# A change to a kernel

A Trainium2 kernel in raw Bass. Each change is traced through the code before it is run; then its result is given, and at the end why.

## The inputs

The reference program's inputs, by name, type and shape:

~~~text
L0_attn_x: float32 [2, 2048, 256]
L0_attn_W1_q: float32 [512, 64]
L0_attn_W2_q: float32 [512, 64]
L0_attn_W1_k: float32 [256, 64]
L0_attn_W2_k: float32 [256, 64]
L0_attn_W_v: float32 [256, 256]
L0_attn_b_v: float32 [256]
L0_attn_W_o: float32 [256, 256]
L0_attn_b_o: float32 [256]
L0_ffn_gate_w: float32 [16, 256]
L0_ffn_gate_b: float32 [16]
L0_ffn_We1: float32 [16, 256, 128]
L0_ffn_be1: float32 [16, 128]
L0_ffn_We2: float32 [16, 128, 256]
L0_ffn_be2: float32 [16, 256]
L0_ffn_We3: float32 [16, 256, 128]
L0_ffn_be3: float32 [16, 128]
L0_ffn_ws1: float32 [256, 256]
L0_ffn_bs1: float32 [256]
L0_ffn_ws2: float32 [256, 256]
L0_ffn_bs2: float32 [256]
L0_ffn_ws3: float32 [256, 256]
L0_ffn_bs3: float32 [256]
~~~

## The kernel

This version passes the check below. Parts that the changes do not touch are left out, as marked.

~~~python
from collections import namedtuple
from contextlib import ExitStack
import concourse.bass as bass
from concourse import mybir
FP32 = mybir.dt.float32
FP16 = mybir.dt.float16
BF16 = mybir.dt.bfloat16
I32 = mybir.dt.int32
ALU = mybir.AluOpType
ACT = mybir.ActivationFunctionType
AX = mybir.AxisListType.X
P = 128
BATCH, T, D = 2, 2048, 256
DC = D // P
TILES = BATCH * T // P
BT = 4
BLOCKS = TILES // BT
BW = BT * P
EPS = 1e-5
E, G, TOPK, INTER = 16, 4, 2, 128
SHARED = 2 * INTER
ROUND = 4
LATE = 2
EARLY = BLOCKS - LATE
STRIP_RING, STRIP_WIDE = 8, 3
SLOT_TILES = -(-((TOPK * TILES * P + E * (P - 1)) // P) // (2 * ROUND)) * 2 * ROUND
FIRST_TURNS = (TOPK * TILES * P + E * (P - 1)) // P
# ... lines 28 to 36 left out
KT = T // P
SCALE = 6.0 ** -0.5
HT, HB, HP = KT, KT // BT, KT * TOPK
HALF_TURNS = (TOPK * HT * P + E * (P - 1)) // P
# ... lines 41 to 50 left out
    sb = lambda name, shape: ctx.enter_context(nc.sbuf_tensor(name, shape, FP32, side="right"))
    core.heads = sb("heads", [P, QC, QW])
    core.below, core.sums = sb("below", [P, QW]), sb("sums", [P, QW])
    core.w_o = sb("attend_w_o", [P, GROUPS // 2, D])
    core.wide = sb("wide", [P, STRIP_RING * STRIP_WIDE, QW])
# ... lines 56 to 60 left out
    core.tokens = part(BLOCKS * DC * BW).rearrange("p (n c w) -> p n c w", n=BLOCKS, c=DC)
    core.ws13 = part(DC * 2 * SHARED).rearrange("p (c f) -> p c f", c=DC)
    core.ws2 = part(SHARED // P * D).rearrange("p (c d) -> p c d", d=D)
    core.s_silu = part(2 * 2 * BW).rearrange("p (q f n) -> p q f n", q=2, f=2)
    core.s_prod = core.heads[:].rearrange("p (q f) n -> p q f n", q=2)
def setup(nc, core, ctx):
    sb = lambda name, shape, dt=FP32: ctx.enter_context(nc.sbuf_tensor(name, shape, dt))
    core.x = sb("x_res", [P, TILES, D])
    core.parts = sb("parts", [P, TILES, 6])
    core.ident = sb("ident", [P, P])
    core.ident16 = sb("ident16", [P, P], FP16)
    core.before = sb("before", [P, P], BF16)
    core.ones = sb("ones", [P, P], BF16)
    core.falling = sb("falling", [P, E])
    core.zero, core.one = sb("zero", [P, 1]), sb("one", [P, 1])
    core.lower4 = sb("lower4", [P, G, G])
    core.full_tiles = sb("full_tiles", [P, TILES])
    core.tile_id = sb("tile_id", [P, SLOT_TILES])
    core.tile_id16 = sb("tile_id16", [P, SLOT_TILES], BF16)
    core.row_id = sb("row_id", [P, P], BF16)
    core.part_id, core.part_one = sb("part_id", [P, 1]), sb("part_one", [P, 1])
    core.tile_of_pair = sb("tile_of_pair", [P, TILES * TOPK], BF16)
    core.slots = sb("slots", [P, TILES, TOPK], I32)
    core.shared_bias = sb("shared_bias", [P, 2 * SHARED // P])
    core.weight = sb("weight", [P, TOPK, TILES])
    core.banks = ctx.enter_context(nc.psum_tensor("banks", [P, 8, 512], FP32))
    core.bank = [core.banks[:, i, :] for i in range(8)]
def fill_constants(pool, core, filled):
# ... lines 89 to 109 left out
    pool.iota(core.tile_of_pair[:], [[1, TILES], [0, TOPK]], base=0, channel_multiplier=0, allow_small_or_imprecise_dtypes=True)
    pool.iota(core.tile_id[:], [[1, SLOT_TILES]], base=0, channel_multiplier=0, allow_small_or_imprecise_dtypes=True).then_inc(filled, 1)
def bn_stats(dve, core, i):
    for j in range(BT):
        t = bass.ds(i * BT + j, 1)
        last = dve.bn_stats(core.parts[:, t, :], core.x[:, t, :].rearrange("p o d -> p (o d)"))
    return last
def sum_half(dve, core, s, half, step, ready):
    some = slice(half * TILES // 2, (half + 1) * TILES // 2)
    parts, mean, gap, var = core.parts[:, some, :], s.mean[:, some], s.gap[:, some], s.var[:, some]
    dve.tensor_tensor(mean, parts[:, :, 1], parts[:, :, 4], ALU.add)
    dve.tensor_tensor(gap, parts[:, :, 1], parts[:, :, 4], ALU.subtract)
    step(dve.tensor_tensor(var, parts[:, :, 2], parts[:, :, 5], ALU.add))
# ... lines 123 to 126 left out
class Statistics:
    STEPS = 3
    def __init__(self, x, sb, sem):
        self.eps = sb("eps", [P, 1])
        self.x, self.sem = x, sem
        self.parts, self.mean, self.gap = sb("parts", [P, 2, BT, 6]), sb("mean", [P, 2, BT]), sb("gap", [P, 2, BT])
        self.var, self.root, self.rstd = sb("var", [P, 2, BT]), sb("root", [P, 2, BT]), sb("rstd", [P, 2, BT])
# ... lines 134 to 157 stand in the diff
    def invert(self, dve, n, q):
        sem = self.sem
        dve.wait_ge(sem.root_ready, n + 1)
        dve.reciprocal(self.rstd[:, q], self.root[:, q]).then_inc(sem.inverse_ready, 1)
        dve.wait_ge(sem.inverse_ready, n + 1)
        dve.scalar_tensor_tensor(self.shift[:, q], self.mean[:, q], -0.5, self.rstd[:, q], ALU.mult, ALU.mult).then_inc(sem.rstd_ready, 1)
    def normalize(self, act, n, q, stage):
        act.wait_ge(self.sem.rstd_ready, n + 1)
        for j in range(BT):
            last = act.activation(stage[:, j, :], self.tile(n * BT + j), ACT.Identity, scale=self.rstd[:, q, j:j + 1], bias=self.shift[:, q, j:j + 1])
        last.then_inc(self.sem.staged, 1)
# ... lines 169 to 184 left out
def has_block(n, lag):
    return not isinstance(n, int) or 0 <= n - lag < BLOCKS
def after(n, first):
    return not isinstance(n, int) or n >= first
def ffn(nc, core, w, x_dram, xn_rows, y_slots, tag):
    ctx = ExitStack()
    with ctx:
        sb = lambda name, shape, dt=FP32: ctx.enter_context(nc.sbuf_tensor(f"{tag}_{name}", shape, dt))
        x, bank = core.x, core.bank
# ... lines 194 to 206 left out
        PAIRS = TILES * TOPK
# ... lines 208 to 231 left out
        slots, weight = core.slots, core.weight
# ... lines 233 to 236 left out
        hint = sb("hint", [P, 1])
        assigned = sb("assigned", [P, TILES * E], BF16)
        sem = semaphores(nc, tag, "filled half_ready gate_loaded shared_loaded experts_loaded "
                         "stat_step var_ready root_ready rstd_ready shift_ready gate_turned gate_ready staged act_staged stage_stored turned "
# ... lines 241 to 250 left out
        def wait_staged(eng, n):
            if n in ACT_BLOCKS:
                eng.wait_ge(sem.act_staged, ACT_BLOCKS.index(n) + 1)
            else:
                eng.wait_ge(sem.staged, sum(m not in ACT_BLOCKS for m in range(n)) + 1)
        stored_in = lambda j: 16 * ((FIRST_TURNS - j + ROUND - 1) // ROUND)
        def tile(buf, t):
            return buf[:, bass.ds(t, 1), :].rearrange("p o d -> p (o d)")
# ... lines 259 to 267 left out
        def runs(n, lag):
            return not isinstance(n, int) or 0 <= n - lag < FIRST_TURNS
        @block.sync
        def _(sp):
# ... lines 272 to 296 left out
            def store_rows(n, j, r):
                sp.wait_ge(sem.y_ready, n + 1)
                sp.dma_start(y_slots[bass.ds(n * P, P), :], y_rows[:, j, :]).then_inc(row_stored[j], 16)
# ... lines 300 to 303 left out
        def _(pe):
# ... lines 305 to 324 left out
            def keep_busy(times):
                for _ in range(times):
                    pe.matmul(bank[7][:, :], core.ones[:], core.ones[:, 0:1].to_broadcast([P, BW]), start=True, stop=True)
            pe.wait_ge(sem.filled, 1)
            keep_busy(42)
            pe.wait_ge(sem.filled, 2)
            for n in range(BLOCKS):
# ... lines 332 to 340 left out
                if n in (1, 2):
                    keep_busy(4)
# ... lines 343 to 359 left out
            def shared_down(i):
                pe.wait_ge(sem.prod_ready, i + 1)
                for j in range(BT):
                    if j % 2 == 0:
                        if i == 0:
                            pe.wait_ge(sem.logits_kept, j // 2 + 1)
                        else:
                            pe.wait_ge(sem.z_added, 2 * (i - 1) + j // 2 + 1)
                    for c in range(SHARED // P):
                        last = pe.matmul(bank[4 + j // 2][:, j % 2 * D:(j % 2 + 1) * D], s_prod[:, i % 2, c, j * P:(j + 1) * P],
                                         ws2[:, c, :], start=(c == 0), stop=(c == SHARED // P - 1))
                    if j % 2:
                        last.then_inc(sem.down_ready, 1)
# ... lines 373 to 376 left out
            shared_down(0)
# ... lines 378 to 382 left out
            shared_down(1)
            for i in range(3, EARLY - 1):
                shared_up(i)
                shared_down(i - 1)
# ... lines 387 to 389 left out
            shared_down(EARLY - 2)
# ... lines 391 to 396 left out
            shared_down(EARLY - 1)
            pe.wait_ge(sem.silu_ready, 2 * EARLY)
            pe.wait_ge(sem.prod_ready, EARLY)
            def emit(n, j, r):
                if runs(n, 0):
                    pe.wait_ge(row_loaded[j], 16 * r + 16)
                    if after(n, 2):
# ... lines 404 to 407 left out
                if runs(n, 1):
# ... lines 409 to 411 left out
                    if after(n, 3):
# ... lines 413 to 419 left out
                if runs(n, 3):
# ... lines 421 to 423 left out
                    if after(n, 5):
                        pe.wait_ge(sem.y_ready, n - 4)
                    else:
# ... lines 427 to 432 stand in the diff
                act.wait_ge(sem.turned, n + 1)
                for c in range(DC):
                    act.activation(xnt[:, n, c, :], bank[DC * (n % 2) + c][:, :], ACT.Copy).then_inc(sem.xnt_ready, 1)
# ... lines 436 to 443 left out
            def take_root(half):
                some = slice(half * TILES // 2, (half + 1) * TILES // 2)
                act.wait_ge(sem.var_ready, half + 1)
                act.activation(s.root[:, some], s.var[:, some], ACT.Sqrt).then_inc(sem.root_ready, 1)
# ... lines 448 to 479 left out
            act.activation(hint[:], s.root[:, 0:1], ACT.Exp)
# ... lines 481 to 499 left out
            def emit(n, j, r):
                if runs(n, 0):
                    expert = act.value_load(expert_of[0:1, bass.ds(n, 1)], min_val=0, max_val=E - 1)
                    if after(n, ROUND):
                        act.wait_ge(sem.prod_done, n - ROUND + 1)
                    act.activation(w_up[:, j, :], w_all[:, bass.ds(expert, 1), 0:UP].rearrange("p o f -> p (o f)"), ACT.Copy
                                   ).then_inc(sem.up_kept, 1)
                    act.wait_ge(sem.rows_turned, n + 1)
                    if after(n, 2):
                        act.wait_ge(sem.up_done, n - 1)
                    act.activation(rows_t[:, j % 2, :], bank[j % 2][:, 0:D], ACT.Copy).then_inc(sem.rows_kept, 1)
                if runs(n, 1):
# ... lines 512 to 514 left out
                    if after(n, 3):
# ... lines 516 to 519 left out
        def _(pool):
            fill_constants(pool, core, sem.filled)
            pool.wait_ge(sem.gate_loaded, 16 * 7)
            half_tiles = PAIRS // TOPK // 2
            for half in range(2):
                pool.iota(value_of[:, half * PAIRS // 2:(half + 1) * PAIRS // 2], [[P, half_tiles], [0, TOPK]],
# ... lines 526 to 529 left out
            def bring(n):
                if n >= ROUND:
                    pool.wait_ge(sem.rows_turned, n - ROUND + 1)
                pool.indirect_dma_start(out=rows_in[:, n % ROUND, :], out_offset=None, in_=xn_rows,
                                        in_offset=bass.IndirectOffsetOnAxis(ap=token_of[:, n:n + 1], axis=0)
# ... lines 535 to 540 left out
        def _(dve):
# ... lines 542 to 548 left out
            def take_parts(i):
                dve.wait_ge(x_loaded[i], 16)
                return bn_stats(dve, core, i)
# ... lines 552 to 556 left out
            def normalize(n):
# ... lines 558 to 560 left out
                last.then_inc(sem.staged, 1)
# ... lines 562 to 584 left out
            def multiply(i):
                if i >= 2:
                    dve.wait_ge(sem.down_ready, 2 * (i - 1))
                for f in range(2):
                    dve.wait_ge(sem.silu_ready, 2 * i + f + 1)
                    dve.wait_ge(sem.up_ready, 4 * i + f + 3)
                    last = dve.scalar_tensor_tensor(s_prod[:, i % 2, f, :], bank[2 + f][:, :], bs[:, 2 + f:3 + f], s_silu[:, i % 2, f, :],
                                                    ALU.add, ALU.mult)
                last.then_inc(sem.prod_ready, 1)
            def add_shared(i):
                for j in range(2):
                    dve.wait_ge(sem.down_ready, 2 * i + j + 1)
                    pair = x[:, i * BT + 2 * j:i * BT + 2 * j + 2, :].rearrange("p n d -> p (n d)")
                    dve.scalar_tensor_tensor(pair, bank[4 + j][:, :], 0.5, pair, ALU.mult, ALU.add).then_inc(sem.z_added, 1)
# ... lines 599 to 736 left out
            def emit(n, j, r):
                if runs(n, 0):
# ... lines 739 to 741 left out
                    dve.tensor_copy(w_down[:, j, :], w_all[:, bass.ds(expert, 1), UP:].rearrange("p o f -> p (o f)")).then_inc(sem.down_kept, 1)
# ... lines 743 to 768 left out
def halves(nc, core, tag, ctx):
    sb = lambda name, shape, dt=FP32: ctx.enter_context(nc.sbuf_tensor(f"{tag}_{name}", shape, dt))
# ... lines 771 to 783 left out
    s.mean, s.gap, s.var, s.rstd, s.minus_half, s.hint = part(HT), part(HT), part(HT), part(HT), part(1), part(1)
# ... lines 785 to 801 left out
    s.sem = semaphores(nc, tag, "gate_loaded bias_loaded shared_loaded gate_turned gate_kept logits_made stat_step var_ready rstd_ready staged turned kept bs2_added logits_kept logits_turned "
# ... lines 803 to 805 left out
class Routing:
    def __init__(self, core, s):
        self.core, self.s, self.steps, self.stat_steps = core, s, 0, 0
# ... lines 809 to 825 left out
    def tiles(self, half):
        return slice(half * HT, (half + 1) * HT)
    def statistics(self, dve, first, tiles):
        s, parts, step = self.s, self.core.parts[:, first:first + tiles, :], self.stat_step
# ... lines 830 to 847 left out
    def normalize(self, dve, n):
# ... lines 849 to 857 left out
        last.then_inc(s.sem.staged, 1)
# ... lines 859 to 908 left out
    def weigh(self, dve, half):
        s, weight = self.s, self.core.weight[:, :, self.tiles(half)]
# ... lines 911 to 925 left out
        s, core, step, spread, rows = self.s, self.core, self.step, self.spread, self.rows
# ... lines 927 to 960 left out
    def mark_tiles(self, dve, first=0, pairs=HP):
        s, core, some = self.s, self.core, slice(first, first + pairs)
# ... lines 963 to 965 left out
    def mark_of_pairs(self, dve, first=0, pairs=HP):
        s, core, some = self.s, self.core, slice(first, first + pairs)
        of_pair = core.tile_of_pair[:, some].rearrange("p (q o) -> p q o", o=1).to_broadcast([P, pairs, HS])
        self.step(dve, dve.tensor_tensor(s.tile_hot[:, some, 1, :], s.tile_hot[:, some, 0, :], of_pair, ALU.mult))
    def scale_tiles(self, dve, first=0, pairs=HP):
# ... lines 971 to 975 left out
    def name_experts(self, dve, half):
        s, core = self.s, self.core
# ... lines 978 to 981 left out
        dve.tensor_copy(core.slots[:, self.tiles(half), :].rearrange("p t k -> p (t k)"), s.slots_f).then_inc(s.sem.slots_ready, 1)
# ... lines 983 to 1004 left out
def attention(nc, core, w, tag, y_slots, xn_rows, second, routing, second_w, y_halves, out, far):
# ... lines 1006 to 1008 left out
    with ExitStack() as ctx:
        made, rest = lines(nc, core, w, f"{tag}_lines", ctx, y_slots, q_dram, k_dram, v_dram, second)
        lines_sem, v_stored, _ = made.semaphores
        weighed, load_first, ends = attend(nc, core, w, f"{tag}_attend", ctx, lines_sem, rest, v_stored, q_dram, k_dram, v_dram,
# ... lines 1013 to 1015 left out
        last = ffn_by_halves(nc, core, ctx, second, routing, ends, made.semaphores[2], second_w, xn_rows, y_halves, "last", out)
# ... lines 1017 to 1044 left out
def lines(nc, core, w, tag, ctx, y_slots, q_dram, k_dram, v_dram, lent):
    sb = lambda name, shape, dt=FP32: ctx.enter_context(nc.sbuf_tensor(f"{tag}_{name}", shape, dt))
    x, bank = core.x, core.bank
    w_now = sb("w_now", [P, DC, 2 * D])
    w_prev = sb("w_prev", [P, DC, P])
    w_o, b_o = sb("w_o", [P, DC, D]), sb("b_o", [P, D])
# ... lines 1051 to 1053 left out
    back = lent.region[:].rearrange("p (q j k d) -> p q j k d", q=2, j=BT, k=TOPK)
    rows_of = sb("rows_of", [P, 2, BT, TOPK], I32)
# ... lines 1056 to 1064 left out
    v_out = lent.more[:].rearrange("p (q t n) -> p q t n", q=2, t=BT)
    values = lambda q, j: v_out[:, q, j, :].rearrange("p (a n) -> p a n", a=2)[:, :, 0:H // 2 * HR].rearrange(
        "p a (h r) -> p a h r", r=HR)[:, :, :, 0:DH]
    sem = semaphores(nc, tag, "weights_loaded stat_turn pick_turn stat_step var_ready root_ready inverse_ready rstd_ready picked first_added combined filled b_wide b_projected b_ready "
# ... lines 1069 to 1075 stand in the diff
        for weight, at in heads:
            n = weight.shape[1]
            sp.dma_start(w_now[:, :, at:at + n], weight[0:D, :].rearrange("(c p) n -> p c n", p=P)).then_inc(sem.weights_loaded, 16)
        for weight, at in heads[0:2]:
            sp.dma_start(w_prev[:, :, at:at + 64], weight[D:2 * D, :].rearrange("(c p) n -> p c n", p=P)).then_inc(sem.weights_loaded, 16)
        sp.dma_start(w_o[:], w["W_o"].rearrange("(c p) n -> p c n", p=P)).then_inc(sem.weights_loaded, 16)
        sp.dma_start(b_v[:], w["b_v"].rearrange("(c p) -> p c", p=P), allow_slow_non_contiguous=True).then_inc(sem.weights_loaded, 16)
        sp.dma_start(b_o[:], over_partitions(w["b_o"], P, D)).then_inc(sem.weights_loaded, 16)
        def step(n, q, r):
            if has_block(n, 2):
                sp.wait_ge(sem.q_ready, 2 * (n - 1))
                sp.sem_inc(sem.store_turn, 1)
                sp.dma_start(q_dram[bass.ds(n - 2, 1), :, :, :].rearrange("o g p n -> p (o g) n"), q_out[:]).then_inc(sem.q_stored, 16)
                sp.wait_ge(sem.k_ready, 2 * (n - 1))
                sp.sem_inc(sem.store_turn, 1)
                sp.dma_start(k_dram[bass.ds(n - 2, 1), :, :, :].rearrange("o g p n -> p (o g) n"), k_out[:]).then_inc(sem.k_stored, 16)
            if has_block(n, 0):
                sp.wait_ge(sem.value_ready, BT * n + BT)
                for j in range(BT):
                    sp.dma_start(v_dram[bass.ds(n, 1), :, j, :, :].rearrange("o g p n -> p (o g) n"),
                                 v_out[:, q, j, 0:H * HR].rearrange("p (g n) -> p g n", g=GROUPS)).then_inc(v_stored[q], 16)
        for n in range(BLOCKS + 2):
            step(n, n % 2, n // 2)
            if n in load_first:
                load_first[n](sp)
    def gpsimd(pool):
# ... lines 1102 to 1108 stand in the diff
                for j in range(BT):
                    for k in range(TOPK):
                        pool.indirect_dma_start(out=back[:, q, j, k, :], out_offset=None, in_=y_slots,
                                                in_offset=bass.IndirectOffsetOnAxis(ap=rows_of[:, q, j, k:k + 1], axis=0)
                                                ).then_inc(fetched[q * BT + j], 16)
        block_steps(pool, step, 0)
    def add_bias(pool, b):
        pool.wait_ge(sem.b_ready, 1)
        pool.wait_ge(sem.staged, b + 1)
        part = x[:, b * BT:(b + 1) * BT, :]
        pool.tensor_tensor(part, part, b_o[:].rearrange("p (o d) -> p o d", o=1).to_broadcast([P, BT, D]), ALU.add).then_inc(sem.bo_added, 1)
    def tensor(pe):
        def shared_up(i):
            for f in range(4):
                if i > 0:
                    if f < 2:
                        pe.wait_ge(sem.late_silu, f + 1)
                    else:
                        pe.wait_ge(sem.late_prod, 1)
# ... lines 1128 to 1131 left out
        def shared_down(i):
            pe.wait_ge(sem.late_prod, i + 1)
            for j in range(BT):
                if i > 0 and j % 2 == 0:
                    pe.wait_ge(sem.late_added, j // 2 + 1)
                for c in range(SHARED // P):
                    last = pe.matmul(bank[6 + j // 2][:, j % 2 * D:(j % 2 + 1) * D], core.s_prod[:, i % 2, c, j * P:(j + 1) * P],
                                     core.ws2[:, c, :], start=(c == 0), stop=(c == SHARED // P - 1))
                if j % 2:
                    last.then_inc(sem.late_down, 1)
        def project_bias():
            pe.wait_ge(sem.b_wide, 1)
            pe.wait_ge(sem.late_added, 2 * LATE)
            for c in range(DC):
                last = pe.matmul(bank[6][:, 0:D], b_v_wide[:, c, :], w_o[:, c, :], start=(c == 0), stop=(c == DC - 1))
            last.then_inc(sem.b_projected, 1)
        shared_up(0)
        shared_up(1)
        shared_down(0)
        pe.wait_ge(sem.filled, 2)
        pe.wait_ge(sem.weights_loaded, WEIGHTS)
        def step(n, q, r):
            if has_block(n, 0):
                pe.wait_ge(sem.staged, n + 1)
                if after(n, 1):
                    pe.wait_ge(sem.xt_ready, 2 * n)
                for c in range(DC):
# ... lines 1159 to 1168 stand in the diff
                    pe.wait_ge(sem.b_ready, 1)
                for side, first, signal in ((0, 6, sem.q_turned), (1, 4, sem.k_turned)):
                    if side == 0 and after(n, 3):
                        pe.wait_ge(sem.q_ready, 2 * (n - 2))
                    if side == 1:
                        pe.wait_ge(sem.value_ready, BT * (min(n, BLOCKS) if isinstance(n, int) else n))
                        if after(n, 3):
# ... lines 1176 to 1183 left out
                        if g % 2:
                            last.then_inc(signal, 1)
            if has_block(n, 0):
                pe.wait_ge(sem.xt_ready, 2 * n + 2)
                for j in range(BT):
                    if after(n, 1):
                        pe.wait_ge(sem.value_ready, BT * (n - 1) + j + 1)
                    if j >= 2 and after(n, 2):
                        pe.wait_ge(sem.k_ready, 2 * (n - 2) + j - 1)
                    now = lambda c: xt[:, c, 1 + j * P:1 + (j + 1) * P]
                    pe.matmul(bank[2 + j], now(0), w_now[:, 0, :], start=True, stop=False)
# ... lines 1195 to 1200 stand in the diff
        pe.wait_ge(sem.feats_ready, BLOCKS)
        if pair:
            pe.wait_ge((sem.q_ready, sem.k_ready)[side], 2 * BLOCKS - 1)
        for g in (2 * pair, 2 * pair + 1):
# ... lines 1205 to 1212 left out
    def keep_last(act, part, held):
        side, pair = part // 2, part % 2
        act.wait_ge((sem.q_stored, sem.k_stored)[side], 16 * (BLOCKS - 1))
        act.wait_ge((sem.q_turned, sem.k_turned)[side], 2 * (BLOCKS - 1) + pair + 1)
        act.activation((q_out, k_out)[side][:, 2 * pair:2 * pair + 2, :].rearrange("p g n -> p (g n)"), held.bitcast(FP16), ACT.Copy
# ... lines 1218 to 1220 left out
        both = feats[:, q, 0, :, 0:4 * PL].rearrange("p n (a c) -> p n a c", a=2)
        act.activation(both[:, :, :, PL:], both[:, :, :, 0:PL], ACT.Copy)
        act.activation(feats[:, q, 1, :, 2 * PL:4 * PL], feats[:, q, 1, :, 0:2 * PL], ACT.Copy).then_inc(sem.feats_ready, 1)
    def scalar(act):
        act.activation(v_out[:].rearrange("p q t n -> p (q t n)"), core.one[:].to_broadcast([P, 2 * BT * (H * HR + 2 * DH)]), ACT.Copy
                       ).then_inc(sem.filled, 1)
        for i in range(LATE):
            for f in range(2):
# ... lines 1229 to 1234 stand in the diff
            act.wait_ge(sem.edge_ready, n + 1)
            for c in range(DC):
                act.activation(xt[:, c, 1:], bank[c], ACT.Copy).then_inc(sem.xt_ready, 1)
        def features(n):
            for buf, first, turned, stored, signal in ((q_out, 6, sem.q_turned, sem.q_stored, sem.q_ready),
                                                       (k_out, 4, sem.k_turned, sem.k_stored, sem.k_ready)):
                if after(n, 1):
# ... lines 1242 to 1246 left out
        def points_and_values(n, q, r):
            if after(n, 2):
                act.wait_ge(sem.subtracted, n - 1)
                act.wait_ge(v_stored[q], 16 * BT * r)
            for j in range(BT):
                act.wait_ge(sem.projected, BT * n + j + 1)
                act.activation(points[:, q, :, j:2 * BT:BT, :, :].rearrange("p b a h c -> p a b (h c)"),
                               bank[2 + j][:, 0:2 * P].rearrange("p (a b n) -> p a b n", a=2, b=2), ACT.Copy).then_inc(sem.points_ready, 1)
                act.activation(values(q, j), bank[2 + j][:, 2 * P:].rearrange("p (a h d) -> p a h d", a=2, d=DH), ACT.Copy
                               ).then_inc(sem.value_ready, 1)
        def step(n, q, r):
            if has_block(n, 3):
# ... lines 1259 to 1264 stand in the diff
                act.wait_ge(sem.subtracted, n - 1)
                act.activation(squares, line[:], ACT.Square).then_inc(sem.squared, 1)
            if has_block(n, 0):
                stats.take_root(act, n, q)
            if has_block(n, 2):
                act.wait_ge(sem.measured, n - 1)
                act.activation(size[:], size[:], ACT.Sqrt).then_inc(sem.size_ready, 1)
            if has_block(n, 0):
# ... lines 1273 to 1279 stand in the diff
    def vector(dve):
        dve.memset(feats, 0.0)
        dve.memset(xt[:], 0.0)
        dve.memset(stats.eps[:], EPS)
# ... lines 1284 to 1287 left out
        def multiply(i):
            for f in range(2):
                dve.wait_ge(sem.late_silu, 2 * i + f + 1)
                dve.wait_ge(sem.late_up, 4 * i + f + 3)
                last = dve.scalar_tensor_tensor(core.s_prod[:, i % 2, f, :], bank[4 + f][:, :], core.shared_bias[:, 2 + f:3 + f],
                                                core.s_silu[:, i % 2, f, :], ALU.add, ALU.mult)
            last.then_inc(sem.late_prod, 1)
        def add_shared(i):
            for j in range(2):
                dve.wait_ge(sem.late_down, 2 * i + j + 1)
                at = (EARLY + i) * BT + 2 * j
                pair = x[:, at:at + 2, :].rearrange("p n d -> p (n d)")
                dve.scalar_tensor_tensor(pair, bank[6 + j][:, :], 0.5, pair, ALU.mult, ALU.add).then_inc(sem.late_added, 1)
        multiply(0)
# ... lines 1302 to 1340 stand in the diff
                done[0] += 1
                ins.then_inc(sem.line_step, 1)
                dve.wait_ge(sem.line_step, (n - 1) * STEPS + done[0])
            return step
        def measure_lines(n, ring):
            step = stepper(n, 0)
            dve.wait_ge(sem.points_ready, BT * n)
            if after(n, 2):
                dve.wait_ge(sem.parts_ready, n - 1)
            now = points[:, ring].rearrange("p b a h c -> p b (a h) c")
            for a in range(3):
                at = (0, 3, 5)[a]
                last = dve.tensor_tensor(terms[:, :, :, at:at + 3 - a], now[:, :, :, a:a + 1].to_broadcast([P, 2, 2 * BT * H, 3 - a]),
                                         now[:, ::-1, :, a + 1:4], ALU.mult)
            step(last)
            dve.tensor_tensor(line[:], terms[:, 0], terms[:, 1], ALU.subtract).then_inc(sem.subtracted, 1)
        def split_lines(n, ring):
# ... lines 1358 to 1365 left out
            if after(n, 3):
# ... lines 1367 to 1376 left out
    return Programs(sync, tensor, scalar, gpsimd, vector, (sem, v_stored, fetched)), rest
# ... lines 1378 to 1382 left out
    units, banks = [], []
# ... lines 1384 to 1398 left out
def attend(nc, core, w, tag, ctx, lines_sem, rest, v_stored, q_dram, k_dram, v_dram, xn_rows, second, routing, second_w):
    sb = lambda name, shape, dt=FP32: ctx.enter_context(nc.sbuf_tensor(f"{tag}_{name}", shape, dt))
    x, banks = core.x, core.banks
# ... lines 1402 to 1412 left out
    sem = semaphores(nc, tag, "w_loaded mask_turn stat_turn shuffle_turn load_turn scores_ready exp_done masked pv_done sums_kept chain_step holds_ready divided heads_ready "
# ... lines 1414 to 1422 left out
    place_of = {(u, h): (b % (RING * WIDE), column) for b, parts in enumerate(score_banks) for u, h, column in parts}
    strip_of = {(u, h): b // WIDE for b, parts in enumerate(score_banks) for u, h, _ in parts}
# ... lines 1425 to 1427 left out
    held_by = [max(u for parts in score_banks[WIDE * i:WIDE * (i + 1)] for u, _, _ in parts) for i in range(N)]
# ... lines 1429 to 1470 left out
    def load_q(sp, g, m):
        i, gr = g // GROUPS * QC + m, place(g)
        sp.dma_start(q_now[:, m * QW:(m + 1) * QW],
                     q_dram[bass.ds(i, 1), bass.ds(gr, 1), :, :].rearrange("o g p n -> p (o g n)")).then_inc(q_loaded[m], 16)
    def load_kv(sp, g, m):
        i, gr = g // GROUPS * QC + m, place(g)
        sp.dma_start(k_now[:, m * QW:(m + 1) * QW],
                     k_dram[bass.ds(i, 1), bass.ds(gr, 1), :, :].rearrange("o g p n -> p (o g n)")).then_inc(kv_loaded[m], 16)
        sp.dma_start(v_now[:, m * BT:(m + 1) * BT, :],
                     v_dram[bass.ds(i, 1), bass.ds(gr, 1), :, :, :].rearrange("o g t p n -> p (o g t) n")).then_inc(kv_loaded[m], 16)
# ... lines 1481 to 1486 left out
    def load_early(sp):
        sp.wait_ge(lines_sem.q_stored, 16 * QC)
        sp.wait_ge(lines_sem.k_stored, 16 * QC)
# ... lines 1490 to 1498 left out
    load_first = {3: load_weights, QC + 2: load_early, QC + 3: load_later}
    def sync(sp):
        sp.wait_ge(lines_sem.q_stored, 16 * BLOCKS)
# ... lines 1502 to 1508 stand in the diff
        sp.dma_start(second.gate_b, over_partitions(second_w["gate_b"], P, E)).then_inc(second.sem.gate_loaded, 16)
        sp.dma_start(second.bs2, over_partitions(second_w["bs2"], P, D)).then_inc(second.sem.gate_loaded, 16)
        def store_normal(n):
            sp.wait_ge(second.sem.staged, n + 1)
# ... lines 1513 to 1522 left out
        for g in range(ALL - 1):
            for m in range(QC - 1):
                sp.wait_ge(sem.scores_ready, N * g + last_strip[last_of[m]] + 1)
                sp.sem_inc(sem.load_turn, 1)
                load_q(sp, g + 1, m)
            for m in range(QC):
                sp.wait_ge(sem.pv_done, U * g + max(u for u, (_, kt, _) in enumerate(units) if kt // BT == m) + 1)
                sp.sem_inc(sem.load_turn, 1)
# ... lines 1531 to 1538 left out
    def tensor(pe):
        def scores(g, i):
# ... lines 1541 to 1546 left out
            for j, parts in enumerate(score_banks[WIDE * i:WIDE * (i + 1)]):
                for u, h, column in parts:
# ... lines 1549 to 1553 left out
        def weigh(g, side, two, u, uses):
# ... lines 1555 to 1562 left out
            if kt == 0 and g == 0 and qc == QC - 1:
                pe.wait_ge(lines_sem.k_ready, 2 * BLOCKS)
            if kt == 0 and qc == QC - 1:
                if side == 1:
                    pe.wait_ge(sem.proj_added, projected_before(two, 0, 1) + 1)
                elif later(g):
# ... lines 1569 to 1577 left out
        def project(two, qc, half, copied, uses):
# ... lines 1579 to 1585 left out
            for j in range(2):
                at = (2 * half + j) * P
                last = pe.matmul(proj_bank(qc, half)[:, j * D:(j + 1) * D], heads[:, qc, at:at + P],
                                 w_o[:, bass.ds(two % (GROUPS // 2), 1), :].rearrange("p o d -> p (o d)"), start=True, stop=True)
            last.then_inc(sem.proj_done, 1)
        def step(g, side, two, i):
# ... lines 1592 to 1599 left out
            if (g, i) in late_at:
# ... lines 1601 to 1603 left out
                elif part == 2:
                    pe.wait_ge(lines_sem.q_ready, 2 * BLOCKS)
# ... lines 1606 to 1610 left out
        def use_rest(g, i):
# ... lines 1612 to 1620 left out
            elif (g, i) in turn_at:
                n, c = turn_at[g, i]
                pe.wait_ge(second.sem.staged, n + 1)
# ... lines 1624 to 1643 left out
        pe.wait_ge(lines_sem.xt_ready, DC * BLOCKS)
        pe.wait_ge(lines_sem.value_ready, BT * BLOCKS)
        pe.wait_ge(lines_sem.q_ready, 2 * (BLOCKS - 1))
        pe.wait_ge(lines_sem.k_ready, 2 * (BLOCKS - 1))
# ... lines 1648 to 1660 left out
    def add_last(dve, half, bank):
        dve.wait_ge(sem.proj_done, projected_before(ALL // 2 - 1, QC - 1, half) + 1)
        at = TILES - BT + 2 * half
        pair = x[:, at:at + 2, :].rearrange("p n d -> p (n d)")
        dve.tensor_tensor(pair, bank, pair, ALU.add).then_inc(sem.proj_added, 1)
# ... lines 1666 to 1689 left out
    def gpsimd(pool):
        def group(g, side, two):
            for qc, strip in blocks:
                u = last_of[qc]
                for n in range(BT):
                    at = (strip + n) % RING * WIDE
                    pool.wait_ge(sem.exp_done, N * g + strip + n + 1)
                    pool.sem_inc(sem.mask_turn, 1)
# ... lines 1698 to 1709 left out
                if u == last_of[2] and g == GATE + 1:
# ... lines 1711 to 1713 left out
                    for n in range(HB):
                        pool.wait_ge(second.sem.staged, n + 1)
# ... lines 1716 to 1719 left out
    def vector(dve):
        def chunk(g, side, two, qc):
# ... lines 1722 to 1730 left out
            dve.sem_inc(sem.shuffle_turn, 1)
# ... lines 1732 to 1744 left out
        def add_half(two, qc, half):
            batch = two // (GROUPS // 2)
            dve.wait_ge(lines_sem.bo_added, (batch + 1) * HB)
            dve.wait_ge(sem.proj_done, projected_before(two, qc, half) + 1)
            pair = x[:, bass.ds(batch * KT + qc * BT + 2 * half, 2), :].rearrange("p n d -> p (n d)")
            dve.tensor_tensor(pair, proj_bank(qc, half), pair, ALU.add).then_inc(sem.proj_added, 1)
        def add_up(two, qc):
            batch = two // (GROUPS // 2)
            if later(two):
                dve.wait_ge(sem.proj_added, projected_before(two, qc, 1) + 1)
                dve.sem_inc(sem.stat_turn, 1)
                bn_stats(dve, core, batch * QC + qc).then_inc(sem.stats_done, 1)
        def keep_tiles(n, c):
# ... lines 1758 to 1761 left out
            dve.sem_inc(second.sem.kept, 1)
        def route_first(g, qc):
# ... lines 1764 to 1783 left out
            elif g == GATE + 1 and qc == 2:
# ... lines 1785 to 1787 left out
                dve.sem_inc(second.sem.logits_kept, 1)
                routing.shift_logits(dve, 0, rest_bank(logits_turn_at[1]))
                dve.wait_ge(second.sem.shifted, 1)
                dve.sem_inc(sem.rest_kept, 1)
# ... lines 1792 to 1795 left out
            elif g == GATE + 2 and qc == 2:
# ... lines 1797 to 1800 left out
                dve.sem_inc(sem.rest_kept, 1)
# ... lines 1802 to 1845 left out
def ffn_by_halves(nc, core, ctx, s, routing, ends, fetched, w, xn_rows, y_halves, tag, out):
    sb = lambda name, shape, dt=FP32: ctx.enter_context(nc.sbuf_tensor(f"{tag}_{name}", shape, dt))
    x, bank, first, before = core.x, core.bank, s.sem, ends.sem
# ... lines 1849 to 1872 left out
    sem = semaphores(nc, tag, "experts_loaded bias_turned bias_ready xnt_ready "
                     "up_ready silu_ready prod_ready down_ready z_added "
                     "rows_turned rows_kept up_kept down_kept up_done gated_ready prod_done y_done y_ready first_added combined out_stored")
# ... lines 1876 to 1891 left out
    def back(t, k):
# ... lines 1893 to 1896 left out
    def sync(sp):
# ... lines 1898 to 1912 left out
        for first_tile, end_tile in OUT_PARTS:
            sp.wait_ge(sem.combined, end_tile)
            sp.dma_start(rows[:, first_tile:end_tile, :], x[:, first_tile:end_tile, :]).then_inc(sem.out_stored, 16)
        sp.wait_ge(sem.out_stored, 16 * len(OUT_PARTS))
    def tensor(pe):
        def turn(n):
            pe.wait_ge(first.staged, n + 1)
# ... lines 1920 to 1933 left out
        def shared_down(i):
            pe.wait_ge(sem.prod_ready, i + 1)
            for j in range(BT):
                if j % 2 == 0 and i >= 1:
                    pe.wait_ge(sem.z_added, 2 * (i - 1) + j // 2 + 1)
                for c in range(SHARED // P):
                    last = pe.matmul(bank[4 + j // 2][:, j % 2 * D:(j % 2 + 1) * D], s_prod[i % 2][:, c, j * P:(j + 1) * P],
                                     ws2[:, c, :], start=(c == 0), stop=(c == SHARED // P - 1))
                if j % 2:
                    last.then_inc(sem.down_ready, 1)
# ... lines 1944 to 2094 left out
    def gpsimd(pool):
        def bring(n):
            if row_before(n) is not None:
                pool.wait_ge(sem.rows_turned, row_before(n) + 1)
            pool.indirect_dma_start(out=rows_in(n), out_offset=None, in_=xn_rows,
                                    in_offset=bass.IndirectOffsetOnAxis(ap=s.token_of[:, place_of_turn(n):place_of_turn(n) + 1], axis=0)).then_inc(row_loaded[row_place(n)], 16)
        def bring_back(t, k):
            if k == 0 and BACK_FIRST <= t < HT:
                pool.wait_ge(sem.combined, t - BACK_FIRST + 1)
            elif k == 0 and t >= HT:
                pool.wait_ge(sem.combined, t - BACK_RING + 1)
            pool.indirect_dma_start(out=back(t, k), out_offset=None, in_=y_halves[t // HT],
                                    in_offset=bass.IndirectOffsetOnAxis(ap=core.slots[:, t, k:k + 1], axis=0)).then_inc(fetch_of(t), 16)
# ... lines 2108 to 2122 left out
        for n in range(ROWS, TURNS):
# ... lines 2124 to 2128 left out
            pair = n - BACK_TURN
# ... lines 2130 to 2134 left out
        for pair in range(TURNS - BACK_TURN, HP):
# ... lines 2136 to 2143 left out
    def vector(dve):
        def add_shared(i):
            for j in range(2):
                dve.wait_ge(sem.down_ready, 2 * i + j + 1)
                pair = x[:, i * BT + 2 * j:i * BT + 2 * j + 2, :].rearrange("p n d -> p (n d)")
                dve.scalar_tensor_tensor(pair, bank[4 + j][:, :], 0.5, pair, ALU.mult, ALU.add).then_inc(sem.z_added, 1)
        def multiply(i):
            if i >= 2:
                dve.wait_ge(sem.down_ready, 2 * (i - 1))
            for f in range(2):
                dve.wait_ge(sem.silu_ready, 2 * i + f + 1)
                dve.wait_ge(sem.up_ready, 4 * i + f + 3)
                last = dve.scalar_tensor_tensor(s_prod[i % 2][:, f, :], bank[2 + f][:, :], bs[:, 2 + f:3 + f], s_silu[i % 2][:, f, :], ALU.add, ALU.mult)
            last.then_inc(sem.prod_ready, 1)
# ... lines 2158 to 2162 left out
        dve.sem_inc(before.stat_turn, 1)
        bn_stats(dve, core, BLOCKS - 1).then_inc(before.stats_done, 1)
# ... lines 2165 to 2191 left out
        def take_weights(n):
# ... lines 2193 to 2195 left out
            dve.tensor_copy(w_down[:, n % ROUND, :], w_all[:, bass.ds(expert, 1), UP:].rearrange("p o f -> p (o f)")).then_inc(sem.down_kept, 1)
# ... lines 2197 to 2210 left out
        def combine(t):
            dve.wait_ge(fetch_of(t), fetches(t))
            dve.wait_ge(sem.z_added, 2 * (t // BT) + t % BT // 2 + 1)
            dve.scalar_tensor_tensor(tile(t), back(t, 0), core.weight[:, 0, t:t + 1], tile(t), ALU.mult, ALU.add).then_inc(sem.first_added, 1)
            dve.wait_ge(sem.first_added, t + 1)
            dve.scalar_tensor_tensor(tile(t), back(t, 1), core.weight[:, 1, t:t + 1], tile(t), ALU.mult, ALU.add).then_inc(sem.combined, 1)
# ... lines 2217 to 2270 left out
BACK_TURN = HALF_TURNS + ROWS + LENT + 6
# ... lines 2272 to 2280 left out
    core = Core()
# ... lines 2282 to 2302 left out
~~~

## The check

Each version is built for the chip and then run in the instruction-level simulator with its race detector on. The run must end, and the outputs must be finite and agree with the reference within bounds. A version can fail by a data race, a semaphore race, a deadlock, NaN or inf, wrong values, a read of memory that it has not written, or a refusal by the build. The simulator fills memory that was never written with NaN and refuses most reads of bytes that still belong to an earlier tile.

## Change 1, to the kernel above

~~~diff
--- before.py
+++ after.py
@@ -134,24 +134,30 @@
         self.shift = sb("shift", [P, 2, BT])
     def tile(self, t):
         return self.x[:, bass.ds(t, 1), :].rearrange("p o d -> p (o d)")
-    def sum_up(self, dve, n, q):
+    def take_parts(self, dve, n, q, tiles):
+        for j in tiles:
+            last = dve.bn_stats(self.parts[:, q, j, :], self.tile(n * BT + j))
+        return last
+    def sum_up(self, dve, n, q, last=None):
         sem, done = self.sem, [0]
         def step(ins):
             done[0] += 1
             ins.then_inc(sem.stat_step, 1)
             dve.wait_ge(sem.stat_step, n * self.STEPS + done[0])
         parts, mean, gap, var = self.parts[:, q], self.mean[:, q], self.gap[:, q], self.var[:, q]
-        if after(n, 2):
-            dve.wait_ge(sem.staged, n - 1)
-            dve.sem_inc(sem.stat_turn, 1)
-        for j in range(BT):
-            last = dve.bn_stats(parts[:, j, :], self.tile(n * BT + j))
+        if last is None:
+            self.wait_turn(dve, n)
+            last = self.take_parts(dve, n, q, range(BT))
         step(last)
         dve.tensor_tensor(mean, parts[:, :, 1], parts[:, :, 4], ALU.add)
         dve.tensor_tensor(var, parts[:, :, 2], parts[:, :, 5], ALU.add)
         step(dve.tensor_tensor(gap, parts[:, :, 1], parts[:, :, 4], ALU.subtract))
         step(dve.scalar_tensor_tensor(gap, gap, D / 4.0, gap, ALU.mult, ALU.mult))
         dve.tensor_tensor(var, gap, var, ALU.add).then_inc(sem.var_ready, 1)
+    def wait_turn(self, dve, n):
+        if after(n, 2):
+            dve.wait_ge(self.sem.staged, n - 1)
+            dve.sem_inc(self.sem.stat_turn, 1)
     def take_root(self, act, n, q):
         act.wait_ge(self.sem.var_ready, n + 1)
         act.activation(self.root[:, q], self.var[:, q], ACT.Sqrt, scale=1.0 / D, bias=self.eps[:]).then_inc(self.sem.root_ready, 1)
@@ -427,6 +433,7 @@
                         pe.wait_ge(sem.z_added, 2 * EARLY)
                     pe.matmul(bank[4 + m][:, 0:D], prod_t[:, at, :], w_down[:, at, 0:D], start=True, stop=True).then_inc(sem.y_done, 1)
             expert_steps(pe, emit, 3)
+            keep_busy(12)
         @block.scalar
         def _(act):
             def keep_tiles(n):
@@ -1069,7 +1076,7 @@
                      "staged turned edge_ready xt_ready projected points_ready value_ready line_step squared measured "
                      "subtracted size_ready parts_ready feats_ready late_up late_silu late_prod late_down late_added store_turn q_turned k_turned q_ready k_ready q_stored k_stored bo_added")
     v_stored, fetched = ring_semaphores(nc, f"{tag}_v_stored", 2), ring_semaphores(nc, f"{tag}_fetched", 2 * BT)
-    stats = Statistics(x, sb, sem)
+    stats, hint = Statistics(x, sb, sem), sb("hint", [P, 1])
     WEIGHTS = 16 * 10
     def sync(sp, load_first):
         heads = [(w["W1_q"], 0), (w["W2_q"], 64), (w["W1_k"], 128), (w["W2_k"], 192), (w["W_v"], 256)]
@@ -1102,7 +1109,7 @@
         def step(n, q, r):
             if has_block(n, 0):
                 if after(n, 2):
-                    pool.wait_ge(sem.combined, n - 1)
+                    pool.wait_ge(sem.combined, 2 * (n - 1))
                 pool.tensor_copy(rows_of[:, q, :, :], core.slots[:, bass.ds(n * BT, BT), :]).then_inc(sem.picked, 1)
                 pool.wait_ge(sem.picked, n + 1)
                 pool.sem_inc(sem.pick_turn, 1)
@@ -1159,10 +1166,6 @@
                     for j in range(BT):
                         last = pe.transpose(bank[c][:, j * P:(j + 1) * P], stage[:, q, j, c * P:(c + 1) * P], core.ident[:])
                 last.then_inc(sem.turned, 1)
-                if isinstance(n, int) and n == 0:
-                    shared_down(1)
-                if isinstance(n, int) and n == 1:
-                    project_bias()
             if has_block(n, 2):
                 pe.wait_ge(sem.feats_ready, n - 1)
                 if isinstance(n, int) and n == 2:
@@ -1195,6 +1198,10 @@
                     for c in range(DC):
                         pe.matmul(bank[2 + j][:, 0:P], xt[:, c, j * P:(j + 1) * P], w_prev[:, c, :], start=False, stop=False)
                     pe.matmul(bank[2 + j], now(1), w_now[:, 1, :], start=False, stop=True).then_inc(sem.projected, 1)
+                if isinstance(n, int) and n == 0:
+                    shared_down(1)
+                if isinstance(n, int) and n == 1:
+                    project_bias()
         block_steps(pe, step, 1)
     def turn_last(pe, part, into):
         side, pair = part // 2, part % 2
@@ -1229,6 +1236,7 @@
                 act.wait_ge(sem.late_up, 4 * i + f + 1)
                 act.activation(core.s_silu[:, i % 2, f, :], bank[2 + f][:, :], ACT.Silu, bias=core.shared_bias[:, f:f + 1]).then_inc(sem.late_silu, 1)
         act.wait_ge(sem.filled, 2)
+        act.activation(hint[:], stats.eps[:], ACT.Sqrt)
         def transposed(n):
             act.wait_ge(sem.turned, n + 1)
             act.activation(xt[:, :, 0:1], xt[:, :, BW:BW + 1], ACT.Copy, scale=goes_on[:, bass.ds(n, 1)]).then_inc(sem.edge_ready, 1)
@@ -1259,6 +1267,9 @@
                 second_copies(act, n - 3, 1 - q)
             if has_block(n, 1):
                 transposed(n - 1)
+            early = isinstance(n, int) and n == 1
+            if early:
+                points_and_values(n - 1, 1 - q, r if q else r - 1)
             if has_block(n, 3):
                 features(n - 3)
             if has_block(n, 2):
@@ -1273,7 +1284,7 @@
                 if after(n, 2):
                     act.wait_ge(sem.turned, n - 1)
                 stats.normalize(act, n, q, stage[:, q])
-            if has_block(n, 1):
+            if has_block(n, 1) and not early:
                 points_and_values(n - 1, 1 - q, r if q else r - 1)
         block_steps(act, step, 2)
     STEPS = 7
@@ -1302,39 +1313,61 @@
         dve.wait_ge(sem.weights_loaded, WEIGHTS)
         dve.tensor_copy(b_v_wide[:], b_v[:].rearrange("p (c o) -> p c o", o=1).to_broadcast([P, DC, P])).then_inc(sem.b_wide, 1)
         def step_block(n, q, r):
-            if has_block(n, 0):
+            first = isinstance(n, int) and n <= 2
+            if isinstance(n, int) and n == 2:
+                measure_lines(n - 1, q)
+                add_shared(1)
+            if first:
+                stats.sum_up(dve, n, q, combine_by_pairs(n, q, r))
+            elif has_block(n, 0):
                 combine(n, q, r)
-            if has_block(n, 2):
+            if has_block(n, 2) and not first:
                 measure_lines(n - 1, q)
-            if has_block(n, 0):
-                dve.wait_ge(sem.combined, n + 1)
+            if has_block(n, 0) and not first:
+                dve.wait_ge(sem.combined, 2 * (n + 1))
                 stats.sum_up(dve, n, q)
-                if isinstance(n, int) and n == 0:
-                    multiply(1)
-                if isinstance(n, int) and n == 2:
-                    dve.wait_ge(sem.b_projected, 1)
-                    dve.tensor_tensor(b_o[:], bank[6][:, 0:D], b_o[:], ALU.add).then_inc(sem.b_ready, 1)
             if has_block(n, 2):
                 dve.wait_ge(sem.squared, n - 1)
                 dve.tensor_reduce(size[:], squares, AX, ALU.add).then_inc(sem.measured, 1)
             if has_block(n, 0):
                 stats.invert(dve, n, q)
-                if isinstance(n, int) and n < LATE:
-                    add_shared(n)
+                if isinstance(n, int) and n == 0:
+                    multiply(1)
+                    add_shared(0)
             if has_block(n, 2):
                 split_lines(n - 1, q)
+            if isinstance(n, int) and n == 2:
+                dve.wait_ge(sem.b_projected, 1)
+                dve.tensor_tensor(b_o[:], bank[6][:, 0:D], b_o[:], ALU.add).then_inc(sem.b_ready, 1)
+        def add_rows(n, q, j, k):
+            t = n * BT + j
+            return dve.scalar_tensor_tensor(stats.tile(t), back[:, q, j, k, :], core.weight[:, k, bass.ds(t, 1)], stats.tile(t),
+                                            ALU.mult, ALU.add)
+        def combine_by_pairs(n, q, r):
+            stats.wait_turn(dve, n)
+            for pair in range(BT // 2):
+                tiles = (2 * pair, 2 * pair + 1)
+                for j in tiles:
+                    dve.wait_ge(fetched[q * BT + j], 16 * TOPK * (r + 1))
+                    last = add_rows(n, q, j, 0)
+                last.then_inc(sem.first_added, 1)
+                dve.wait_ge(sem.first_added, 2 * n + pair + 1)
+                for j in tiles:
+                    last = add_rows(n, q, j, 1)
+                last.then_inc(sem.combined, 1)
+                dve.wait_ge(sem.combined, 2 * n + pair + 1)
+                last = stats.take_parts(dve, n, q, tiles)
+            return last
         def combine(n, q, r):
             for k in range(TOPK):
                 for j in range(BT):
-                    t = n * BT + j
                     if k == 0:
                         dve.wait_ge(fetched[q * BT + j], 16 * TOPK * (r + 1))
-                    last = dve.scalar_tensor_tensor(stats.tile(t), back[:, q, j, k, :], core.weight[:, k, bass.ds(t, 1)], stats.tile(t),
-                                                    ALU.mult, ALU.add)
+                    last = add_rows(n, q, j, k)
                 if k == 0:
-                    last.then_inc(sem.first_added, 1)
-                    dve.wait_ge(sem.first_added, n + 1)
-            last.then_inc(sem.combined, 1)
+                    last.then_inc(sem.first_added, 2)
+                    dve.wait_ge(sem.first_added, 2 * (n + 1))
+            last.then_inc(sem.combined, 2)
         def stepper(n, ahead):
             done = [ahead]
             def step(ins):
@@ -1502,7 +1535,7 @@
         sp.wait_ge(lines_sem.k_stored, 16 * BLOCKS)
         for stored in v_stored:
             sp.wait_ge(stored, 16 * BT * BLOCKS // 2)
-        sp.wait_ge(lines_sem.combined, BLOCKS)
+        sp.wait_ge(lines_sem.combined, 2 * BLOCKS)
         sp.wait_ge(lines_sem.measured, BLOCKS)
         sp.wait_ge(lines_sem.squared, BLOCKS)
         sp.dma_start(second.gate_rows, second_w["gate_w"]).then_inc(second.sem.gate_loaded, 16)
~~~

### Trace

1. The hunks, in order.
 - `Statistics`: `take_parts` and `wait_turn` are split out of `sum_up`, which may now receive `last`. Touches `parts`, `staged`, `stat_turn`, `stat_step`.
 - ffn PE: `keep_busy(12)` after `expert_steps`, writing bank 7 and reading `core.ones`.
 - lines: a new `hint` [P, 1] FP32.
 - Pool: the `combined` threshold doubles.
 - PE: `shared_down(1)` and `project_bias()` move from after the transposes to after the projection of the same step (banks 6, 7; projection banks 2 to 5).
 - ACT: a `Sqrt` into `hint`; at n == 1 `points_and_values(0)` runs right after `transposed(0)`.
 - DVE: blocks 0 to 2 combine by pairs; `multiply(1)` and `add_shared(0)` move after `invert`; `add_shared(1)` goes to n == 2; the `b_o` update goes to the end of n == 2; `first_added` and `combined` count 2 per block.
 - attend SP: waits `combined` at `2 * BLOCKS`.

2. `sum_up` with `last` given. Does the count `STEPS = 3` hold? The calls are `step(last)`, `step(... gap ...)` and `step(scalar_tensor_tensor ...)`, so three per block: block 0 waits 1 to 3, block 1 waits 4 to 6. `wait_turn` runs once in either branch, because `combine_by_pairs` calls it and `sum_up` calls it only when `last is None`. The two `bn_stats` of pair 0 precede those of pair 1 on the VectorE queue, which the Trainium skill's PSUM page calls strict FIFO, and the increment rides on the last one, as it did with four tiles before.

3. The new counts. Block 0: `first_added` 1, 2 and `combined` 1, 2. Block 1: 3, 4. Block 2: 5, 6. Block 3 adds 2 at once, giving 8, and waits `2 * (n + 1)` = 8. Block 7 ends at 16 = `2 * BLOCKS`. Pool at n = 2 waits `2 * (n - 1)` = 2, which is block 0 complete, before `back[:, 0]` is refilled; at n = 7 it waits 12, which is block 5. All agree. The increment of 2 on a compute instruction departs from the overview's "compute semaphores by 1"; whether the builder objects is not settled by the printed lines. Other waits on `combined`, if any, would stand in omitted lines.

4. Pair combine, n = 2, q = 0, r = 1. `fetched[j]` must reach 64, both gathers of both rounds. `add_rows(k=0)` for tiles 8, 9, wait 5; `add_rows(k=1)`, wait 5 on `combined`; then `bn_stats` of tiles 8, 9. Each read of `x` after a write has a semaphore wait between. Closed.

5. `keep_busy(12)`: does anybody else hold bank 7? Down-projection t = n - 3 waits `y_ready` at n - 4, which frees turn t - 2, so two banks, 4 and 5, suffice; rows use `bank[j % 2]`. Whether the experts use bank 7 at all is in omitted lines. The next printed writer of bank 7 is `shared_down` in lines, also PE, with its own start flag. `core.ones` is from `setup` and is read the same way after `filled`. Nothing printed conflicts.

6. `act.activation(hint[:], stats.eps[:], ACT.Sqrt)`: is `eps` written? DVE runs `dve.memset(stats.eps[:], EPS)`; ACT waits `filled` at 2, one of which is ACT's own fill. The second increment is in omitted lines after the memset on DVE. `hint` is never read, and it is a few bytes.

7. PE move. What did `shared_down(1)` provide besides its own result? Its first line is `pe.wait_ge(sem.late_prod, i + 1)`, so at i = 1 PE waited until `multiply(1)` had finished. `multiply(1)` reads `bank[4 + f][:, :]`, banks 4 and 5, filled by `shared_up(1)`. The projection of block 0 then writes `bank[2 + j]` for j = 0..3, which is banks 2, 3, 4, 5. So the removed position was also a guard for banks 4 and 5. The question is whether another order replaces it.

8. PE step 0 after the change, from printed lines: `wait_ge(sem.staged, 1)`; no `xt_ready` wait because `after(0, 1)` is false; transposes into banks 0 and 1; `turned` 1; `has_block(0, 2)` false; `wait_ge(sem.xt_ready, 2)`; then j = 0..3. For j = 2 and 3 the `value_ready` and `k_ready` waits are off, since `after(0, 1)` and `after(0, 2)` are false. Writes to banks 4 and 5 go out with `start=True`. Only then comes `shared_down(1)` with its `late_prod` wait of 2. The earlier `shared_up(1)` waits only `late_prod` 1, that is `multiply(0)`.

9. Does `staged` 1 imply `multiply(1)`? `staged` needs ACT `normalize(0)`, which waits `rstd_ready` 1, incremented by the `shift` instruction in `invert`. DVE step 0 is now `sum_up`, `invert`, `multiply(1)`, `add_shared(0)`. The increment of `rstd_ready` precedes `multiply(1)`. In the old order `multiply(1)` stood before `invert`, so that path also guarded the banks; this second guard goes with the same change.

10. Does `xt_ready` 2 imply it? ACT step 1 begins with `transposed(0)`: waits `turned` 1 and its own `edge_ready` 1, copies banks 0 and 1, increments `xt_ready`. Before it ACT has only `take_root(0)` (`var_ready` 1, before `invert`) and `normalize(0)`. ACT never waits `late_prod` in the printed lines of this path. The silu reads of banks 2 and 3 are safe, because ACT performs them before `normalize(0)`; banks 4 and 5 are not covered.

11. So DVE's reads of banks 4 and 5 in `multiply(1)` and PE's writes of banks 4 and 5 for j = 2, 3 of block 0 have no chain between them. In time the DVE read probably comes first, since PE still waits for four normalizing activations, transposes and copies. Timing is not an order: the Trainium skill's PSUM page says PSUM must be semaphore-guarded by bank × quadrant, and a TensorE write against a VectorE read there is a collision.

12. Remaining: deadlock? PE step 0 finishes on ACT's `transposed(0)`, then `shared_down(1)` needs `late_prod` 2 and `late_added` 1, 2, given by DVE step 0. ACT step 1 early `points_and_values(0)` needs `projected` 1 to 4, given before `shared_down(1)`. DVE step 2 `measure_lines(1, 0)` needs `points_ready` 4, then `late_down` 3, 4: both available. PE `project_bias` in step 1 needs `late_added` 4, from DVE step 2, and `xt_ready` 4 from ACT step 2's start. DVE's final `b_projected` wait is met, and PE step 2 waits `b_ready` before touching bank 6. No cycle.

13. Bank 6 stays ordered: `add_shared(1)` reads, `late_added` 4, `project_bias` writes, `b_projected`, DVE reads, `b_ready`, then the `q` transposes.

14. Weighing: counts, pair combine and progress hold. The fault that the printed lines show on every schedule is the unordered pair on banks 4 and 5, `multiply(1)` against the projection of block 0, since `shared_down(1)` with its `late_prod` wait now follows the projection, and `multiply(1)` now follows the increment of `rstd_ready`. Values would likely still be right, so the race detector is the place where it should appear. The forecast is a data race.

Verdict before the run: it fails with a data race (chance of passing: 10 in 100).

### Result

The version failed with a data race.

~~~text
PsumBankConflict: PSUM bank conflict (core 0): PE WRITE(banks) and the earlier DVE READ(banks) both use PSUM bank 4, partitions 0-31, and nothing orders them: the earlier instruction is DVE instruction #454 and engine PE is only synchronized with DVE instructions through #453.
Prior Instruction I-14993 : DVE TensorScalarPtr wait:S[attn_lines_late_up]>=7 out=[dt.float32@heads_set+1024:[[2048, 128], [1, 512]]] in=[dt.float32@banks_set+2048:[[4096, 128], [1, 512]], dt.float32@shared_bias_set+2:[[4, 128], [1, 1]], dt.float32@wide_set+10752:[[12288, 128], [1, 512]]] op0=AluOpType.add reverse0=False op1=AluOpType.mult reverse1=False apply_transpose=False is_tensor_scalar_addr=False is_scalar_tensor_tensor=True is_tensor_tensor_scan=False negate_second_output=False 
Current Instruction I-3721 :  PE Matmult out=[dt.float32@banks_set+2048:[[4096, 128], [1, 512]]] in=[dt.float32@attn_lines_w_now_set:[[1024, 128], [1, 512]], dt.float32@attn_lines_xt_set+257:[[1026, 128], [1, 128]]] start_tensor_calc=True stop_tensor_calc=False tile_size=(128, 128) tile_position=(0, 0) 
~~~

## Trying a fix

Steps 7 to 11 found this. `late_up` at least 7 and `shared_bias` offset 2 mark `multiply(1)`, f = 0, DVE #454, reading bank 4. The `Matmult` with `xt` offset 257 is block 0, j = 2. PE must have `late_prod` 2 before that bank; f = 1 likewise covers bank 5.

~~~diff
--- before.py
+++ after.py
@@ -1192,4 +1192,6 @@
                     if after(n, 1):
                         pe.wait_ge(sem.value_ready, BT * (n - 1) + j + 1)
+                    if j == 2 and isinstance(n, int) and n == 0:
+                        pe.wait_ge(sem.late_prod, 2)
                     if j >= 2 and after(n, 2):
                         pe.wait_ge(sem.k_ready, 2 * (n - 2) + j - 1)
~~~

`late_prod` 2 follows both reads of `multiply(1)`, so one wait before j = 2 covers banks 4 and 5. It cannot close a cycle: `multiply(1)` needs only `late_silu` 4 and `late_up` 8, given before PE's block steps, and `invert(0)`, which ACT serves before needing `projected`. The moved `shared_down(1)` and `project_bias()` stay in place. The remaining risk is a later fault hidden by this one, such as a left-out wait on the doubled `combined`. Chance of passing: 84 in 100.

The patched version passed the check.

The run confirms that a `late_prod` 2 wait before j = 2 orders banks 4 and 5 and closes no cycle in the simulator; the patched version was not run on a chip. The patch cures the fault and keeps every hunk of the change. It only stops block 0's projections for j = 2 and 3 from starting before `multiply(1)` ends, and such a start is the race itself. Moving `multiply(1)` back before `invert` would also restore the order, but would undo that move.

## Why change 1 failed

The rule that decides the case is from the Trainium skill's PSUM page: accesses of different engines to PSUM must be semaphore-guarded by bank × quadrant. Before the change the `late_prod` wait at the head of `shared_down(1)` guarded these banks, and so did the path from `multiply(1)` through `invert`, `staged`, `turned` and `xt_ready`. On a chip an overlap gives `PSUM_COLLISION` and mostly wrong data in the read; a late read would give projection values to `s_prod`. Whether the timing overlaps is not run.

The trace in hindsight. Steps 7 to 10 decided it, and they hold. Step 1 is false in "`multiply(1)` and `add_shared(0)` move after `invert`": `add_shared(0)` already followed `invert`, through `if isinstance(n, int) and n < LATE`; only `multiply(1)` crossed it. The other counts, recomputed, hold: `combined` ends at 16, `fetched` needs 64 at block 2, `late_down` 3 and 4. Steps 5 and 6 leaned on left-out lines for bank 7 and the second `filled`, and step 3 left the increment by 2 open; the patched version keeps these and passes, so the check accepts them. The pass also bears out step 12's finding of no cycle. The trace named no second fault, and the run showed none.

To carry over. When a block with a wait is moved later in one engine's program, list every bank or buffer that the wait also protected and look for another chain; when the other engine's access is moved past the increment that formed that chain, the chain is gone too.
